# A change to a kernel

A Trainium2 kernel in raw Bass for eight cores. Each change is traced through the code before it is run; then its result is given, and at the end why.

## The inputs

From the reference program:

~~~python
kernel_name = 'mk_adaln_d2_jaxref_r8_92a024'
~~~

The reference program's inputs, by name, type and shape, before any split over the cores:

~~~text
L0_attn_x: float32 [2, 1024, 256]
L0_attn_W_DKV: float32 [256, 64]
L0_attn_b_DKV: float32 [64]
L0_attn_W_DQ: float32 [256, 64]
L0_attn_b_DQ: float32 [64]
L0_attn_W_UK: float32 [64, 256]
L0_attn_b_UK: float32 [256]
L0_attn_W_UV: float32 [64, 256]
L0_attn_b_UV: float32 [256]
L0_attn_W_UQ: float32 [64, 256]
L0_attn_b_UQ: float32 [256]
L0_attn_W_KR: float32 [256, 16]
L0_attn_b_KR: float32 [16]
L0_attn_W_QR: float32 [256, 16]
L0_attn_b_QR: float32 [16]
L0_attn_W_O: float32 [256, 256]
L0_attn_b_O: float32 [256]
L0_ffn_gate_w: float32 [32, 256]
L0_ffn_w_gate: float32 [32, 256, 96]
L0_ffn_w_up: float32 [32, 256, 96]
L0_ffn_w_down: float32 [32, 96, 256]
L0_c: float32 [2, 256]
L0_wmod: float32 [256, 1536]
L1_attn_wq: float32 [256, 256]
L1_attn_bq: float32 [256]
L1_attn_wk: float32 [256, 256]
L1_attn_bk: float32 [256]
L1_attn_wv: float32 [256, 256]
L1_attn_bv: float32 [256]
L1_attn_wo: float32 [256, 256]
L1_attn_bo: float32 [256]
L1_ffn_w_gate: float32 [256, 8]
L1_ffn_w_gate_up: float32 [8, 256, 256]
L1_ffn_w_down: float32 [8, 128, 256]
L1_ffn_w_sh_gate_up: float32 [256, 1024]
L1_ffn_w_sh_down: float32 [512, 256]
L1_c: float32 [2, 256]
L1_wmod: float32 [256, 1536]
~~~

## The kernel

This version passes the check below. Parts that the changes do not touch are left out, as marked.

~~~python
from contextlib import ExitStack
import numpy as np
import concourse.bass as bass
from concourse import mybir
F32 = mybir.dt.float32
I32 = mybir.dt.int32
F16 = mybir.dt.float16
BF16 = mybir.dt.bfloat16
ALU = mybir.AluOpType
ACT = mybir.ActivationFunctionType
AX = mybir.AxisListType
CORES = 8
P = 128
B, S, D = 2, 1024, 256
OWN = B * S // CORES
NT, NO = S // P, OWN // P
CH = 512
NC, CT = S // CH, CH // P
KT = D // P
H, DH = 16, 16
G, HG = 4, 4
# ... lines 22 to 25 left out
E1, I1, TOP1, ISH = 8, 128, 2, 512
NF0 = E0 * I0 // P
NF1 = (E1 * I1 + ISH) // P
NSH = ISH // P
WT = 3 * D
VH = DH + 1
VW = H * VH + 16
KVW = D + 2 * (P + 1)
EPS = 1e-5
ROOT_BITS = 0x5F3759DF - (1 << 22) - (1 << 31)
SHIFT_A, SCALE_A, SHIFT_B, SCALE_B = range(4)
HALVES = 2 * G
STEPS = HALVES * NT
UNITS = CT * HG
MAXIMA = HALVES * UNITS
ROW_AT = 6
AFTER = {1: [("values", 0)], 7: [("project", 1, 0)], 11: [("project", 1, 1)], 15: [("values", 1), ("project", 2, 0),
# ... lines 43 to 49 stand in the diff
FREED = [(g + 1) * 2 * HG * S // (4 * WT) for g in range(G)]
def build(nc, a, out):
    with ExitStack() as ctx:
        def sb(name, shape, dt=F32):
            return ctx.enter_context(nc.sbuf_tensor(name, shape, dt))
        def sem(name):
            return ctx.enter_context(nc.semaphore(name))
        psum = ctx.enter_context(nc.psum_tensor("psum", [P, 8 * 512], F32))
        bank = [psum[:, i * 512:(i + 1) * 512] for i in range(8)]
# ... lines 59 to 64 left out
        O_HT = max(O_UP + 2048, O_W1 + (NF1 + 2) * 2 * WT * 2)
        O_XH = O_HT + KT * S * 4
        O_ACT = O_XH + 2 * CT * D * 4
# ... lines 68 to 77 left out
        hT = part(O_HT, KT * S).rearrange("p (k t) -> p k t", k=KT)
# ... lines 79 to 88 left out
        W1 = part(O_W1, (NF1 + 2) * 2 * WT, F16).rearrange("p (j h n) -> p j h n", j=NF1 + 2, h=2)
        O_L1 = CT * KVW * 4 + 64
        kv1 = part(0, CT * KVW).rearrange("p (t n) -> p t n", t=CT)
        wo1 = part(O_L1, KT * D).rearrange("p (k n) -> p k n", k=KT)
        wos1 = part(O_L1 + 2048, KT * D).rearrange("p (k n) -> p k n", k=KT)
        bo1 = part(O_L1 + 6144, D)
        tmpc = xh[:, 1, 0:KT, :]
        tmpa = part(O_L1 + 9216, CT * D)
# ... lines 97 to 102 stand in the diff
        lat16 = part(O_ACT, 2 * 2 * 2 * CH, F16)[0:LK].rearrange("p (c s h t) -> p c s h t", c=2, s=2, h=2)
        probs = shared[:, :].rearrange("p (r i t) -> p r i t", r=2, i=HG)
        hhi = part(O_ACT, KT * S, F16).rearrange("p (k t) -> p k t", k=KT)
        hlo = part(O_ACT + 4096, KT * S, F16).rearrange("p (k t) -> p k t", k=KT)
        wgu = part(O_ACT + 8192, 2 * CH).rearrange("p (e t) -> p e t", e=2)
        ahi = shared[:, 0:2 * CH].bitcast(F16).rearrange("p (e t) -> p e t", e=4)
        alo = shared[:, 2 * CH:4 * CH].bitcast(F16).rearrange("p (e t) -> p e t", e=4)
# ... lines 110 to 118 left out
        kv0 = small[:, 0:CT * KVW].rearrange("p (t n) -> p t n", t=CT)
        bkv = small[:, CT * KVW:CT * KVW + 2 * D]
# ... lines 121 to 131 left out
        st6 = sb("st6", [P, NT, 6])
# ... lines 133 to 139 left out
        qT = wsel[:, 0:KT * OWN].rearrange("p (k t) -> p k t", k=KT)
# ... lines 141 to 146 left out
        ident = sb("ident", [P, P])
# ... lines 148 to 155 left out
        gw1 = sb("gw1", [P, KT, E1])
        bq = sb("bq", [P, KT])
        eps = sb("eps", [P, 1])
        mv = sb("mv", [P, NT, 2])
        sd = sb("sd", [P, NT])
        rs = sb("rs", [P, NT])
# ... lines 162 to 173 stand in the diff
            apart = O_CTX // 2 + (2 * g + (1, 1, 0)[k]) * S - key
            return a16[:, key:key + 2 * apart].rearrange("p (o n) -> p o n", o=2)[:, :, 0:S]
        def ctx_cols(g, lo, n):
            off = (O_CTX + g * 4 * S) // 4 + lo
            return arena[:, off:off + n]
        ld_c, ld_ident, ld_const, ld_gw = sem("ld_c"), sem("ld_ident"), sem("ld_const"), sem("ld_gw")
        ld_wd, ld_up = sem("ld_wd"), sem("ld_up")
        ld_minus = [sem(f"ld_minus{k}") for k in range(2)]
        ld_onehot = sem("ld_onehot")
        st_routing, ld_wbc = sem("st_routing"), [sem(f"ld_wbc{k}") for k in range(AHEAD)]
        ld_mod = [sem(f"ld_mod{l}") for l in range(3)]
        ld_x = [sem(f"ld_x{c}") for c in range(NC)]
        zeros_ready, gps_ready, gate_raw = sem("zeros_ready"), sem("gps_ready"), sem("gate_raw")
        ld_modcols, row_copied = sem("ld_modcols"), sem("row_copied")
        ld_wo, ld_selB, ld_l1, ld_bkv = sem("ld_wo"), sem("ld_selB"), sem("ld_l1"), sem("ld_bkv")
        const_ready, sc_ready, scb_ready, modps_ready, mod_ready = (
            sem("const_ready"), sem("sc_ready"), sem("scb_ready"), sem("modps_ready"), sem("mod_ready"))
        dve_self, pool_self = sem("dve_self"), sem("pool_self")
        ln_var, ln_sd, xh_ready, tr_done, hT_ready, h32_ready, hhi_ready, hlo_ready = (
            sem("ln_var"), sem("ln_sd"), sem("xh_ready"), sem("tr_done"), sem("hT_ready"),
            sem("h32_ready"), sem("hhi_ready"), sem("hlo_ready"))
        latps_ready, lat_ready, lat_hi, lat_lo, up_split, up_ready, hi_done, lo_done, vps_ready, v_done, pool_init = (
            sem("latps_ready"), sem("lat_ready"), sem("lat_hi"), sem("lat_lo"), sem("up_split"), sem("up_ready"),
            sem("hi_done"), sem("lo_done"), sem("vps_ready"), sem("v_done"), sem("pool_init"))
        stack_ld = [sem(f"stack_ld{g}") for g in range(G)]
        max_ready, max_free, m_ready, mps_ready, mT_ready, mrow_ld = (
            sem("max_ready"), sem("max_free"), sem("m_ready"), sem("mps_ready"), sem("mT_ready"), sem("mrow_ld"))
        s_ready, exp_done, pv_done, pv_copied = sem("s_ready"), sem("exp_done"), sem("pv_done"), sem("pv_copied")
        ld_sums, rsum_ready, ld_rT, rb_ready, norm_done, wos_ready, op_ready, x_new = (
            [sem(f"ld_sums{c}") for c in range(NC)], sem("rsum_ready"), [sem(f"ld_rT{c}") for c in range(NC)],
            sem("rb_ready"), sem("norm_done"), sem("wos_ready"), sem("op_ready"), sem("x_new"))
        lg_ready, lgs_ready, e_ready, route_ready, wtr_done, wT_ready = (
            sem("lg_ready"), sem("lgs_ready"), sem("e_ready"), sem("route_ready"), sem("wtr_done"), sem("wT_ready"))
        ld_stage, w_split, w_hi = [sem(f"ld_stage{n}") for n in range(2)], sem("w_split"), sem("w_hi")
        moe = [dict((n, sem(f"{n}{l}")) for n in ("g_ready", "silu_done", "u_ready", "wb_ready", "u_read", "wgu_done",
                                                  "hi_ready", "a_ready", "down_done", "y_read"))
               for l in range(2)]
# ... lines 211 to 216 stand in the diff
        out_done = sem("out_done")
        def halves_before(n, c):
            return KT * (piece(n, c) - NC)
# ... lines 220 to 222 left out
        def tiles(n, c):
            return CT if n < 2 or (n, c) == (2, 0) else NO
        def first_tile(n, c):
            return CT + NO * (c - 1) if n == 2 and c else CT * c
        def tiles_through(n, c):
            return sum(tiles(*at) for at in PIECES[:piece(n, c) + 1])
        def tr_bank(n, c, k):
# ... lines 230 to 237 stand in the diff
            return 0 if h == 0 else (h - 1) * 32 + (ROW_AT + 1) * HG + h
        slots = [("project", 0, 0), ("project", 0, 1)]
        for m in range(MAXIMA):
# ... lines 241 to 259 left out
        SD2, TR2, KV2, Q2 = 4, 7, 11, 15
        block = ctx.enter_context(nc.Block())
        @block.sync
        def _(sp):
            sp.dma_start(cT[:, :], a["cT"]).then_inc(ld_c, 16)
            sp.dma_start(wmod[:, 0, :, 0:2 * D], a["wmod0"][:, :, 0:2 * D]).then_inc(ld_mod[0], 16)
            sp.dma_start(x[:, CT:NT, :], a["x"][CH:S, :].rearrange("(n p) d -> p n d", p=P)).then_inc(ld_x[1], 16)
            sp.wait_ge(ld_up, 3 * 16)
            sp.dma_start(wmod[:, 0, :, 2 * D:6 * D], a["wmod0"][:, :, 2 * D:6 * D]).then_inc(ld_mod[1], 16)
            sp.dma_start(wmod[:, 1], a["wmod1"]).then_inc(ld_mod[2], 16)
            for dst, src in ((bd[:, :], a["bd"]), (bd8[:, :], a["bd8"])):
                sp.dma_start(dst, src).then_inc(ld_const, 16)
# ... lines 272 to 275 left out
            def load_sums(c):
                sp.wait_ge(pv_copied, G * (c + 1))
                for g in range(G):
                    sp.dma_start(sums[32 * g:32 * (g + 1), c, :],
                                 ctx_cols(g, c * CH, CH)[DH:P:32, :]).then_inc(ld_sums[c], 16)
            def load_reciprocals(c):
                sp.wait_ge(rsum_ready, c + 1)
                for k in range(3):
                    sp.dma_start(rT[k * H:(k + 1) * H, c, :], sparts[:, c, k, :]).then_inc(ld_rT[c], 16)
            for g in range(G):
                sp.wait_ge(hi_done, 4 * (g + 1))
                if g == 2:
                    sp.wait_ge(gps_ready, 2)
                    sp.wait_ge(row_copied, 3)
                if g == 3:
                    sp.wait_ge(mrow_ld, 2 * 16)
                load_stack(g, 0)
                sp.wait_ge(lo_done, 4 * (g + 1))
                load_stack(g, 1)
                load_stack(g, 2)
                if g == 0:
                    sp.wait_ge(row_copied, 3)
# ... lines 298 to 303 left out
            sp.wait_ge(wT_ready, NC)
            sp.dma_start(routing_d, wT).then_inc(st_routing, 16)
            sp.wait_ge(st_routing, 16)
            sp.wait_ge(moe[0]["wb_ready"], NF0)
            for j in range(NF0):
# ... lines 309 to 314 stand in the diff
                cut = e1 * I0 - j * P
# ... lines 316 to 324 stand in the diff
        @block.gpsimd
        def _(pool):
            v = nc.gpsimd
            v.memset(vals[:, :, :], 1.0).then_inc(pool_init, 1)
            pool.wait_ge(ld_x[0], 16)
            for dst, src in ((wd[:, :, :], a["wd"]), (b81[0:LK, :], a["b81"])):
                pool.dma_start(dst, src).then_inc(ld_wd, 16)
            pool.wait_ge(ld_x[1], 16)
            pool.dma_start(pe81, a["pe81"]).then_inc(ld_wd, 16)
            for dst, src in ((up32[0], a["wuq"]), (up32[1], a["wuk"]), (up32[2], a["wuv"])):
                pool.dma_start(dst, src).then_inc(ld_up, 16)
            for dst, src in ((gw0[:, :, :], a["gw0"]), (gw1[:, :, :], a["gw1"]), (bq[:, :], a["bq1"])):
                pool.dma_start(dst, src).then_inc(ld_gw, 16)
# ... lines 338 to 344 left out
            pool.wait_ge(latps_ready, 2 * NC)
# ... lines 346 to 365 left out
            for g in range(G):
                v.tensor_tensor(wos[:, g, :], wopad[:, g, :], gate[:, 0, 0, :], ALU.mult).then_inc(wos_ready, 1)
# ... lines 368 to 391 left out
            for n in range(PAIRS0 + PAIRS1):
                if n == 0 or n in FREED:
                    done = G + (FREED.index(n) + 1 if n else 0)
                    pool.wait_ge(pv_done, min(done + 1, HALVES) * NT)
                if n == PAIRS0:
                    pool.wait_ge(x_new, NT)
# ... lines 398 to 400 left out
            pool.wait_ge(ld_l1, 2 * 16)
            for k in range(KT):
                v.tensor_tensor(wos1[:, k, :], wo1[:, k, :], gate[:, 1, 0, :], ALU.mult).then_inc(wos_ready, 1)
            v.tensor_tensor(gate[:, 0, 0, :], bo1, gate[:, 1, 0, :], ALU.mult).then_inc(pool_self, 1)
            pool.wait_ge(pool_self, 15)
            pool.wait_ge(xh_ready, 2 * NT + CT)
            for t in range(NO):
                v.tensor_tensor(x[:, t, :], x[:, t, :], gate[:, 0, 0, :], ALU.add).then_inc(xb_ready, 1)
        @block.scalar
        def _(act):
            act.dma_start(x[:, 0:CT, :], a["x"][0:CH, :].rearrange("(n p) d -> p n d", p=P)).then_inc(ld_x[0], 16)
            act.dma_start(ident[:, :], a["ident"]).then_inc(ld_ident, 16)
# ... lines 413 to 416 left out
            def for_latents(c):
                for k in range(KT):
                    act.wait_ge(tr_done, KT * c + k + 1)
                    nc.scalar.activation(hT[:, k, c * CH:(c + 1) * CH], bank[tr_bank(0, c, k)], ACT.Identity,
                                         bias=modulation(0, SHIFT_A, k),
                                         scale=modulation(0, SCALE_A, k)).then_inc(hT_ready, 1)
            def high_halves(n, c, ks=range(KT)):
                l, kind = n // 2, (SCALE_A, SHIFT_A) if n % 2 == 0 else (SCALE_B, SHIFT_B)
                w, lo = tiles(n, c) * P, first_tile(n, c) * P
                for k in ks:
# ... lines 427 to 433 stand in the diff
                t0 = first_tile(n, c)
                t1 = t0 + tiles(n, c)
                act.wait_ge(ln_var, piece(n, c) + 1)
                nc.scalar.activation(sd[:, t0:t1], mv[:, t0:t1, 1], ACT.Sqrt, bias=eps[:, :]).then_inc(ln_sd, 1)
            def lat_cast(c, s_):
                act.wait_ge(lat_ready, 2 * c + s_ + 1)
                nc.scalar.activation(lat16[:, c, s_, 0, :], lat[:, c, s_, :], ACT.Copy).then_inc(lat_hi, 1)
# ... lines 441 to 449 left out
            def empty_slot(e):
                kind, *at = slots[e]
                if kind == "project":
                    g, c = at
                    for o, dst in enumerate((srcq, srck)):
                        act.wait_ge(up_ready, 2 * (2 * g + c) + o + 1)
                        nc.scalar.activation(dst[:, g, 0, c * CH:(c + 1) * CH], pair(e)[:, o * CH:(o + 1) * CH],
                                             ACT.Copy).then_inc(hi_done, 1)
                elif kind == "values":
                    act.wait_ge(pool_init, 1)
                    act.wait_ge(vps_ready, CT * (at[0] + 1))
                    for t in range(CT):
                        vt = vals[:, at[0] * CT + t, 0:H * VH].rearrange("p (h e) -> p h e", h=H)
                        src = pair(e)[:, t * D:(t + 1) * D].rearrange("p (h e) -> p h e", h=H)
                        nc.scalar.activation(vt[:, :, 0:DH], src, ACT.Copy).then_inc(v_done, 1)
            def max_row(h):
# ... lines 466 to 468 left out
                else:
                    act.wait_ge(latps_ready, 2 * NC)
                nc.scalar.activation(mT, bank[row_slot(h) % 3][0:HG, 0:CH // 2].bitcast(F16),
                                     ACT.Copy).then_inc(mT_ready, 1)
                q, g = divmod(h, G)
                act.wait_ge(mT_ready, h + 1)
                act.dma_start(qst[96:97, g, :, q * CH:(q + 1) * CH], mT).then_inc(mrow_ld, 16)
            def copy_context(h):
                q, g = divmod(h, G)
                act.wait_ge(pv_done, (h + 1) * NT)
                act.wait_ge(stack_ld[g], LOADS)
                nc.scalar.activation(ctx_cols(g, q * CH, CH), bank[3], ACT.Copy).then_inc(pv_copied, 1)
            def router_exp(n, n_exp, nt):
                act.wait_ge(lgs_ready, n + 1)
                nc.scalar.activation(prob[:, 0:nt, 0:n_exp], prob[:, 0:nt, 0:n_exp], ACT.Exp).then_inc(e_ready, 1)
            def router_out(n, n_exp, lo, nt):
                act.wait_ge(wtr_done, n + 1)
                if n == 1:
                    act.wait_ge(moe[0]["wb_ready"], NF0)
                    nc.scalar.activation(wT, bank[7][0:E0, 0:CH], ACT.Copy).then_inc(wT_ready, 1)
# ... lines 489 to 491 left out
                nc.scalar.activation(w3T[0:3 * n_exp, lo:lo + nt * P],
                                     bank[7][0:3 * n_exp, 0:nt * P // 2].bitcast(BF16), ACT.Copy).then_inc(wT_ready, 1)
            for e in range(BEFORE):
                empty_slot(e)
                if slots[e][0] == "maximum" and slots[e][1] in BESIDE[KT - 1::KT]:
                    k = BESIDE.index(slots[e][1]) // KT
                    if k < 3:
                        act.wait_ge(modps_ready, k + 2)
                        nc.scalar.activation(mod_row.rearrange("o (p n m) -> o p n m", p=P, n=3)[:, :, k, :],
                                             bank[(3, 0, 3)[k]][0:1, :].rearrange("o (p m) -> o p m", p=P),
                                             ACT.Copy).then_inc(row_copied, 1)
                    else:
                        act.wait_ge(gps_ready, k - 2)
                        nc.scalar.activation(gate[:, k - 3].rearrange("p a d -> p (a d)"), bank[k - 2],
                                             ACT.Copy).then_inc(gate_raw, 1)
                if e == ROW0:
                    max_row(0)
            act.wait_ge(lat_lo, 2 * NC)
            for n in range(STEPS):
# ... lines 511 to 513 left out
                for i in range(HG):
                    act.wait_ge(s_ready, n * HG + i + 1)
                    nc.scalar.activation(probs[:, r % 2, i, :], bank[score_slot(h, r, i) % 3], ACT.Exp,
                                         scale=DH ** -0.5).then_inc(exp_done, 1)
# ... lines 518 to 525 left out
                if r == ROW_AT and h < HALVES - 1:
                    max_row(h + 1)
                if n == TR0:
                    high_halves(1, 0, (0,))
# ... lines 530 to 538 stand in the diff
                z = bank[7][:, k * OWN:(k + 1) * OWN]
                nc.scalar.activation(qT[:, k, :], z, ACT.Relu, bias=bq[:, k:k + 1])
                nc.scalar.activation(tmpc[:, k, :], z, ACT.Exp, bias=bq[:, k:k + 1]).then_inc(eq_ready, 1)
            def experts(l, nf, n_chunks, w):
                s = moe[l]
                def cast(tau):
                    act.wait_ge(s["wgu_done"], tau + 1)
                    if tau >= 4:
                        act.wait_ge(s["down_done"], tau - 3)
                    nc.scalar.activation(ahi[:, tau % 4, 0:w], wgu[:, tau % 2, 0:w],
                                         ACT.Copy).then_inc(s["hi_ready"], 1)
                for tau in range(n_chunks * nf):
                    act.wait_ge(s["g_ready"], tau + 1)
                    if tau >= 2:
                        act.wait_ge(s["wgu_done"], tau - 1)
                    nc.scalar.activation(sil[:, tau % 2, 0:w], bank[2 + tau % 2][:, 0:w],
                                         ACT.Silu).then_inc(s["silu_done"], 1)
                    if l == 1 and tau == 3:
# ... lines 557 to 564 stand in the diff
                        if tau == SD1:
                            norm_sd(1, 1)
                        if tau == TR1:
                            high_halves(1, 1)
                        if tau == EXP1:
                            router_exp(1, E0, CT)
                        if tau == WT1:
                            router_out(1, E0, CH, CT)
                        if tau == nf + SD2:
                            norm_sd(2, 0)
                        if tau == nf + TR2:
# ... lines 576 to 592 stand in the diff
                                     bank[4 + t % 2][:, 0:D].rearrange("p (k t) -> p k t", k=KT),
# ... lines 594 to 599 stand in the diff
            mm = nc.tensor.matmul
            def modulate(at, n):
                l, m = divmod(n, 8)
                for k in range(KT):
                    ins = mm(at, wmod[:, l, k, m * P:(m + 1) * P], sc[:, k, l:l + 1],
                             start=(k == 0), stop=(k == KT - 1))
                return ins
            def norm_tr(n, c):
                pe.wait_ge(xh_ready, tiles_through(n, c))
# ... lines 609 to 615 stand in the diff
                for k in range(KT):
                    ins = mm(bank[4 + 2 * c + s_][0:LK, :], wd[:, k, s_ * LK:(s_ + 1) * LK],
                             hT[:, k, c * CH:(c + 1) * CH], start=(k == 0), stop=(k == KT - 1))
                ins.then_inc(latps_ready, 1)
            PASSES = ((0, 0), (0, 1), (1, 0))
            def project(ps, g, c):
                for s_ in range(2):
# ... lines 623 to 655 left out
            def fill_slot(e):
                if e >= 2:
                    kind, *at = slots[e - 2]
                    if kind == "project":
                        pe.wait_ge(lo_done, 2 * (2 * at[0] + at[1] + 1))
# ... lines 661 to 671 left out
            def keep_clock(operand, b, n):
                for _ in range(n):
                    mm(bank[b], operand[:, 0:P], operand[:, 0:CH], start=True, stop=True)
# ... lines 675 to 779 left out
            for n in range(STEPS):
# ... lines 781 to 812 left out
                    for g in range(2 * (n - SPREAD0), 2 * (n - SPREAD0) + 2):
                        spread(0, g, 4 + g)
                if n == TR0:
# ... lines 816 to 825 stand in the diff
                    for o, (k, wh, h) in enumerate(terms1):
                        ins = mm(bank[b][:, m * OWN:(m + 1) * OWN],
# ... lines 828 to 836 stand in the diff
                                 start=(n == 0), stop=(n == NT - 1))
                        if n == NT - 1:
                            ins.then_inc(kvb_ps, 1)
            def experts(l, W, nf, n_chunks, w):
                s = moe[l]
                ct = w // P
# ... lines 843 to 869 left out
                def routing(c, j):
# ... lines 871 to 878 left out
                    if j == (0, NSH)[l]:
                        pe.wait_ge(wT_ready, (c, NC)[l] + 1)
# ... lines 881 to 907 left out
                def next_layer(j):
# ... lines 909 to 911 left out
                    if 0 <= n < CT:
                        if n == 0:
                            pe.wait_ge(hlo_ready, KT * (NC + 1))
                            pe.wait_ge(w_split, PAIRS0 + PAIRS1)
                        if n >= 2:
                            pe.wait_ge(kv_done, n - 1)
                        keys_values(n, 6 + n % 2)
                    if j == Q2:
                        pe.wait_ge(kv_done, CT)
                        queries(7)
                def down(c, j):
                    tau = c * nf + j
                    pe.wait_ge(s["a_ready"], tau + 1)
                    if j == 0 and c:
                        pe.wait_ge(s["y_read"], ct // 2 * c)
# ... lines 927 to 933 left out
                    ins.then_inc(s["down_done"], 1)
                for tau in range(n_chunks * nf + 2):
# ... lines 936 to 940 left out
                    if l == 0 and tau == 0:
                        router(0, E0, ct)
                    if l == 1 and tau == 3:
                        router(2, E1, ct)
                    if tau < n_chunks * nf:
                        routing(c, j)
                    if tau >= 2:
# ... lines 948 to 976 stand in the diff
                    ins = nc.tensor.transpose(bank[4 + n % 2][:, k * P:(k + 1) * P], o_tok(n, k), ident[:, :])
                ins.then_inc(otr_done, 1)
            pe.wait_ge(wos_ready, G + KT)
            for n in range(NO):
                pe.wait_ge(oT_ready, n + 1)
                for k in range(KT):
                    ins = mm(bank[6 + n % 2][:, 0:D], qT[:, k, n * P:(n + 1) * P], wos1[:, k, :],
# ... lines 984 to 987 left out
            pe.wait_ge(x_new, 2 * NT + NO)
# ... lines 989 to 991 left out
        def _(dve):
            v = nc.vector
            own = [0]
            def step(ins):
                own[0] += 1
                ins.then_inc(dve_self, 1)
                dve.wait_ge(dve_self, own[0])
            v.memset(hhi[:, 0, :], 0.0).then_inc(zeros_ready, 1)
            step(v.memset(eps[:, :], EPS))
            def stats(n, c):
                t0 = first_tile(n, c)
                t1 = t0 + tiles(n, c)
                for t in range(t0, t1):
                    ins = v.bn_stats(st6[:, t, :], x[:, t, :])
                step(ins)
                for t in range(t0, t1):
                    ins = v.bn_aggr(mv[:, t, :], st6[:, t, :])
                ins.then_inc(ln_var, 1)
                if (n, c) == (1, 0):
                    dve.wait_ge(ln_var, piece(n, c) + 1)
# ... lines 1012 to 1019 left out
            def xhat(n, c):
                t0 = first_tile(n, c)
                cols = slice(t0, t0 + tiles(n, c))
                if (n, c) == (1, 0):
                    inverse_root(cols)
                else:
                    dve.wait_ge(ln_sd, piece(n, c) + 1 - (1 if n else 0))
                    step(v.reciprocal(rs[:, cols], sd[:, cols]))
                for m in range(t0, t0 + tiles(n, c)):
                    v.tensor_scalar(xh[:, m // CT, m % CT, :], x[:, m, :], mv[:, m, 0:1], rs[:, m:m + 1], ALU.subtract,
                                    ALU.mult).then_inc(xh_ready, 1)
            def one_more(n0, n1):
                cols = mod[:, :, :].rearrange("p l m -> p (l m)")[:, 4 * n0:4 * n1]
                scale = cols.rearrange("p (n s k) -> p n s k", s=2, k=KT)[:, :, 1, :]
# ... lines 1034 to 1042 left out
            def empty_slot(e):
                kind, *at = slots[e]
                ps = pair(e)
# ... lines 1046 to 1097 left out
            v.tensor_copy(id16[:, :], ident[:, :]).then_inc(const_ready, 1)
# ... lines 1099 to 1105 left out
            def normalise(c, g, b):
                dve.wait_ge(rb_ready, c * G + g + 1)
                z = ctx_cols(g, c * CH, CH)
                v.tensor_tensor(z, bank[b], z, ALU.mult).then_inc(norm_done, 1)
            def residual(n, b):
                dve.wait_ge(op_ready, n + 1)
                v.tensor_tensor(x[:, n, :], bank[b][:, 0:D], x[:, n, :], ALU.add).then_inc(x_new, 1)
            def modulated(n, c):
                l, kind = n // 2, (SCALE_A, SHIFT_A) if n % 2 == 0 else (SCALE_B, SHIFT_B)
                w, lo = tiles(n, c) * P, first_tile(n, c) * P
                for o, k in enumerate((1, 0)):
                    dve.wait_ge(tr_done, KT * piece(n, c) + k + 1)
# ... lines 1118 to 1124 stand in the diff
                cols = slice(lo, lo + tiles(n, c) * P)
                dve.wait_ge(h32_ready, halves_before(n, c) + KT)
                for k in range(KT):
                    dve.wait_ge(hhi_ready, halves_before(n, c) + k + 1)
                    v.tensor_tensor(hlo[:, k, cols], hT[:, k, cols], hhi[:, k, cols],
# ... lines 1130 to 1156 left out
            def router_weights(n, n_exp, nt):
# ... lines 1158 to 1167 left out
                for k in range(3):
# ... lines 1169 to 1172 left out
                    else:
                        step(ins)
                        step(v.tensor_tensor(pr, pr, part3, ALU.subtract))
            def keys_values(n, b):
                dve.wait_ge(ld_bkv, 16)
                dve.wait_ge(kvps_ready, n + 1)
                v.tensor_tensor(kv_tile(n)[:, 0:D], bank[b][:, 0:D], bkv[:, 0:D], ALU.add)
# ... lines 1180 to 1188 stand in the diff
                dve.wait_ge(eq_ready, k + 1)
                v.scalar_tensor_tensor(qT[:, k, :], tmpc[:, k, :], 1.0, qT[:, k, :], ALU.min,
                                       ALU.add).then_inc(q_ready, 1)
            def experts(l, nf, n_chunks, w):
                s = moe[l]
                ct = w // P
                def low(tau):
                    dve.wait_ge(s["hi_ready"], tau + 1)
                    v.tensor_tensor(alo[:, tau % 4, 0:w], wgu[:, tau % 2, 0:w], ahi[:, tau % 4, 0:w],
                                    ALU.subtract).then_inc(s["a_ready"], 1)
                def add_experts(c, through, left, count):
                    dve.wait_ge(s[left], count)
                    dve.wait_ge(s["down_done"], (c + 1) * nf)
                    def gated(k):
                        g2 = gate[:, l, 1, :].unsqueeze(1).to_broadcast([P, 2, D])
                        v.tensor_tensor(through[:, k, :].rearrange("p (t d) -> p t d", t=2),
                                        bank[k].rearrange("p (t d) -> p t d", t=2), g2,
                                        ALU.mult).then_inc(s["y_read"], 1)
                    def added(k):
                        xc = x[:, c * ct + 2 * k:c * ct + 2 * k + 2, :]
# ... lines 1209 to 1221 stand in the diff
                    dve.wait_ge(s["y_read"], (c + 1) * ct // 2)
                    for k in range(ct // 2):
                        added(k)
                    if l == 0:
                        dve.wait_ge(x_new, NT + (c + 1) * ct)
                        stats(2, c)
                def next_layer(j):
                    if j == SD2 + 1:
                        xhat(2, 0)
                    if j == TR2:
                        modulated(2, 0)
                    if j == TR2 + 1:
                        low_halves(2, 0)
# ... lines 1235 to 1244 stand in the diff
                        for o in range(2):
                            reciprocal_part(1, 2 * (tau - RECIP1) + o)
                    if SPREAD1 <= tau < SPREAD1 + G:
# ... lines 1248 to 1250 left out
                    if tau == OUT1 + CT - 1:
                        dve.wait_ge(x_new, NT)
# ... lines 1253 to 1265 left out
                for tau in range(n_chunks * nf):
# ... lines 1267 to 1271 left out
                    if not routed and tau >= 2:
                        dve.wait_ge(s["a_ready"], tau - 1)
                    if routed:
                        v.tensor_tensor(gu[:, e, 0:w], bank[4][:, 0:w], sil[:, e, 0:w], ALU.mult).then_inc(s["u_read"], 1)
                    else:
                        v.tensor_tensor(wgu[:, e, 0:w], bank[4][:, 0:w], sil[:, e, 0:w],
                                        ALU.mult).then_inc(s["wgu_done"], 1)
# ... lines 1279 to 1284 left out
                    if routed:
                        weight = bank[5][:, 0:w]
                        if c:
                            dve.wait_ge(ld_wbc[j % AHEAD], 2 * 16 * (j // AHEAD + 1))
# ... lines 1289 to 1292 left out
                        v.tensor_tensor(wgu[:, e, 0:w], weight, gu[:, e, 0:w],
                                        ALU.mult).then_inc(s["wgu_done"], 1)
# ... lines 1295 to 1307 left out
            dve.wait_ge(x_new, CT)
            stats(1, 0)
            xhat(1, 0)
            modulated(1, 0)
            low_halves(1, 0)
            router_logits(0, E0, CT, 6)
# ... lines 1314 to 1334 stand in the diff
                dve.wait_ge(kvb_ps, hh + 1)
                v.tensor_tensor(kvb[:, hh, 0:P], bank[hh][:, 0:P], bd[:, :], ALU.mult)
                v.tensor_scalar(kvb[:, hh, P:P + 8], bd8[:, :], bank[hh][:, P:P + 1], None,
# ... lines 1338 to 1344 stand in the diff
                for hh in range(2):
                    r8 = red[:, 1, hh * 8:(hh + 1) * 8].unsqueeze(2).to_broadcast([P, 8, DH])
                    ins = v.tensor_tensor(o_tok(n, hh).rearrange("p (h e) -> p h e", h=8),
                                          ps[:, hh, 0:P].rearrange("p (h e) -> p h e", h=8), r8, ALU.mult)
                ins.then_inc(o_ready, 1)
            dve.wait_ge(xb_ready, NO)
# ... lines 1351 to 1358 stand in the diff
            router_logits(2, E1, NO, 6)
            experts(1, NF1, 1, OWN)
def constants():
# ... lines 1362 to 1364 left out
    onehot = np.zeros((3 * E0, E0 * I0 // 2 + E1 * P // 2), np.float32)
    for k in range(3):
        for e in range(E0):
            onehot[k * E0 + e, e * I0 // 2:(e + 1) * I0 // 2] = ones_bf16
        for e in range(E1):
            lo = E0 * I0 // 2 + e * P // 2
# ... lines 1371 to 1388 left out
def layout(f):
# ... lines 1390 to 1415 left out
    def moe(g, u, dn):
# ... lines 1417 to 1431 left out
    d["wo1"] = ktiles(f["L1_attn_wo"].T)
# ... lines 1433 to 1457 left out
~~~

## The check

Each version is built for the chip and then run in the instruction-level simulator with its race detector on. The run must end, and the outputs must be finite and agree with the reference within bounds. A version can fail by a data race, a semaphore race, a deadlock, NaN or inf, wrong values, a read of memory that it has not written, or a refusal by the build. The simulator fills memory that was never written with NaN and refuses most reads of bytes that still belong to an earlier tile.

## Change 1, to the kernel above

~~~diff
--- before.py
+++ after.py
@@ -43,7 +43,7 @@
                                                                              ("project", 2, 1)],
          31: [("project", 3, 0), ("project", 3, 1)]}
 AHEAD = 3
-BKV_AT = 7
+BKV_AT, WO_AT, ONES_AT = 7, 12, 9
 BESIDE = (2, 4, 5, 6, 8, 9, 10, 12, 13, 14)
 FIRST, RATE = 7 * HG - 2, 11
 PAIRS0, PAIRS1 = NF0 // 2, NF1 // 2 + 1
@@ -97,6 +97,9 @@
         tmpb = part(O_L1 + 13312, CT * D)
         kvb = part(O_L1 + 17408, 2 * 136).rearrange("p (h n) -> p h n", h=2)
         assert O_L1 + 17408 + 2 * 136 * 4 <= O_W1
+        W0_BELOW = -(-(O_L1 + 7168) // (2 * WT * 2))
+        KV1_BELOW = -(-O_L1 // (2 * WT * 2))
+        assert W0_BELOW <= WO_AT - AHEAD and KV1_BELOW <= ONES_AT - 2
         x = sb("x", [P, NT, D])
         shared = sb("shared", [P, 4096])
         lat = shared[0:LK, 0:2 * 2 * CH].rearrange("p (c s t) -> p c s t", c=2, s=2)
@@ -162,12 +165,14 @@
         red = sb("red", [P, 2, H])
         def o_tok(n, k):
             return tmpa[:, n * D + k * P:n * D + (k + 1) * P]
+        KV_BANK = (4, 5, 2, 3)
+        def kv_psum(t0, n):
+            b = KV_BANK[t0]
+            return psum[:, b * 512:(b + n) * 512].rearrange("p (t n) -> p t n", t=n)
         def kv_tile(n):
             return (kv1 if n // CT else kv0)[:, n % CT]
-        def key_pair(c, k):
-            keys = (kv1 if c else kv0)[:, 2 * k:2 * k + 2, 0:D]
-            place = tmpb[:, 2 * k * D:2 * (k + 1) * D] if c else hT[:, k, CH:2 * CH]
-            return keys, place.rearrange("p (t d) -> p t d", t=2)
+        def key_pair(k):
+            return kv0[:, 2 * k:2 * k + 2, 0:D], hT[:, k, CH:2 * CH].rearrange("p (t d) -> p t d", t=2)
         def key_and_query(g, i, k):
             a16 = arena[i * QK:(i + 1) * QK, :].bitcast(F16)
             key = O_SRCK // 2 + (2 * g + (0, 1, 0)[k]) * S
@@ -211,6 +216,7 @@
         kvps_ready, kv_done, qps_ready, ek_ready, eq_ready, k_ready, q_ready = (
             sem("kvps_ready"), sem("kv_done"), sem("qps_ready"), sem("ek_ready"), sem("eq_ready"), sem("k_ready"),
             sem("q_ready"))
+        v1_ready = sem("v1_ready")
         kvb_ps, kvb_ready, num_ready, o_ready, otr_done, oT_ready, xb_ready = (
             sem("kvb_ps"), sem("kvb_ready"), sem("num_ready"), sem("o_ready"), sem("otr_done"), sem("oT_ready"),
             sem("xb_ready"))
@@ -230,8 +236,11 @@
             if n == 1:
                 return 6 + k if c else 4 + k
             if n == 2:
-                return (6, 2, 6)[c] + k
+                return 6 + k
             return 2 * c + k
+        def tr_out(n, c, k):
+            at = NO * P if (n, c) == (2, 2) else 0
+            return bank[tr_bank(n, c, k)][:, at:at + tiles(n, c) * P]
         def score_slot(h, r, i):
             return h * 32 + r * HG + i + (h + 1) + (1 if r > ROW_AT and h < HALVES - 1 else 0)
         def row_slot(h):
@@ -309,6 +318,10 @@
                 if j == BKV_AT:
                     sp.wait_ge(w_split, PAIRS0 + PAIRS1)
                     sp.dma_start(bkv, a["bkv1"]).then_inc(ld_bkv, 16)
+                if j == WO_AT:
+                    sp.wait_ge(moe[0]["down_done"], NF0 + W0_BELOW)
+                    for dst, s_ in ((wo1[:, :, :], a["wo1"]), (bo1, a["bo1"])):
+                        sp.dma_start(dst, s_).then_inc(ld_l1, 16)
                 if j >= AHEAD:
                     sp.wait_ge(moe[0]["wgu_done"], NF0 + j - AHEAD + 1)
                 e0, e1 = j * P // I0, (j * P + P - 1) // I0
@@ -316,9 +329,6 @@
                 for p0, p1, e in ((0, cut, e0), (cut, P, e1)):
                     sp.dma_start(wbc[p0:p1, j % AHEAD, :],
                                  routing_d[e:e + 1, :].to_broadcast([p1 - p0, CH])).then_inc(ld_wbc[j % AHEAD], 16)
-            sp.wait_ge(moe[0]["down_done"], NC * NF0)
-            for dst, s_ in ((wo1[:, :, :], a["wo1"]), (bo1, a["bo1"])):
-                sp.dma_start(dst, s_).then_inc(ld_l1, 16)
             sp.wait_ge(x_new, 2 * NT + 2 * NO)
             sp.dma_start(out.rearrange("(n p) d -> p n d", p=P), x[:, 0:NO, :]).then_inc(out_done, 16)
             sp.wait_ge(out_done, 16)
@@ -427,7 +437,7 @@
                     act.wait_ge(tr_done, KT * piece(n, c) + k + 1)
                     if k:
                         act.wait_ge(h32_ready, halves_before(n, c) + k)
-                    nc.scalar.activation(hhi[:, k, lo:lo + w], bank[tr_bank(n, c, k)][:, 0:w], ACT.Identity,
+                    nc.scalar.activation(hhi[:, k, lo:lo + w], tr_out(n, c, k), ACT.Identity,
                                          bias=modulation(l, kind[1], k),
                                          scale=modulation(l, kind[0], k)).then_inc(hhi_ready, 1)
             def norm_sd(n, c):
@@ -530,9 +540,9 @@
                 if n == EXP0:
                     router_exp(0, E0, CT)
             copy_context(HALVES - 1)
-            def key_exp(c, k):
-                keys, place = key_pair(c, k)
-                act.wait_ge(kv_done, c * CT + 2 * (k + 1))
+            def key_exp(k):
+                keys, place = key_pair(k)
+                act.wait_ge(kv_done, 2 * (k + 1))
                 nc.scalar.activation(place, keys, ACT.Exp).then_inc(ek_ready, 1)
             def query_features(k):
                 act.wait_ge(qps_ready, 1)
@@ -557,8 +567,6 @@
                         router_out(2, E1, 0, NO)
                     if tau >= 1:
                         cast(tau - 1)
-                    if l == 1 and tau == 1:
-                        router_exp(2, E1, NO)
                     if l == 0:
                         if tau == 0:
                             router_out(0, E0, 0, CT)
@@ -576,17 +584,24 @@
                             high_halves(2, 0)
                         if tau == nf + Q2:
                             for k in range(2):
-                                key_exp(0, k)
+                                key_exp(k)
                             for k in range(KT):
                                 query_features(k)
                 cast(n_chunks * nf - 1)
             experts(0, NF0, NC, CH)
             norm_sd(2, 1)
+            high_halves(2, 1, (0,))
             norm_sd(2, 2)
-            high_halves(2, 1)
+            high_halves(2, 1, (1,))
+            nc.scalar.activation(red[:, 0, 0:1], eps[:, :], ACT.Exp)
             high_halves(2, 2)
-            for k in range(2):
-                key_exp(1, k)
+            for t, n in ((0, 2), (2, 1), (3, 1)):
+                act.wait_ge(kvps_ready, CT + t + n)
+                nc.scalar.activation(tmpb[:, t * D:(t + n) * D].rearrange("p (t d) -> p t d", t=n),
+                                     kv_psum(t, n)[:, :, 0:D], ACT.Exp).then_inc(ek_ready, 1)
+                nc.scalar.activation(kv1[:, t:t + n, D:KVW].rearrange("p t (h e) -> p t h e", h=2)[:, :, :, 0:P],
+                                     kv_psum(t, n)[:, :, D:2 * D].rearrange("p t (h e) -> p t h e", h=2),
+                                     ACT.Copy).then_inc(v1_ready, 1)
             for t in range(NO):
                 act.wait_ge(otr_done, t + 1)
                 nc.scalar.activation(qT[:, :, t * P:(t + 1) * P],
@@ -594,6 +609,7 @@
                                      ACT.Copy).then_inc(oT_ready, 1)
             norm_sd(3, 0)
             high_halves(3, 0)
+            router_exp(2, E1, NO)
             experts(1, NF1, 1, OWN)
         @block.tensor
         def _(pe):
@@ -609,7 +625,7 @@
                 for k in range(KT):
                     for t in range(tiles(n, c)):
                         m = first_tile(n, c) + t
-                        ins = nc.tensor.transpose(bank[tr_bank(n, c, k)][:, t * P:(t + 1) * P],
+                        ins = nc.tensor.transpose(tr_out(n, c, k)[:, t * P:(t + 1) * P],
                                                   xh[:, m // CT, m % CT, k * P:(k + 1) * P], ident[:, :])
                     ins.then_inc(tr_done, 1)
             def latent(c, s_):
@@ -816,10 +832,12 @@
                     norm_tr(1, 0)
             values(STEPS - 1)
             terms1 = [(k, wh, h) for k in range(KT) for wh, h in ((0, hhi), (0, hlo), (1, hhi))]
+            def biases(b):
+                mm(bank[b], ident[:, :], bkv[:, :], start=True, stop=False)
             def keys_values(n, b):
                 for o, (k, wh, h) in enumerate(terms1):
                     ins = mm(bank[b], h[:, k, n * P:(n + 1) * P], W1[:, NF1 + k, wh, 0:2 * D],
-                             start=(o == 0), stop=(o == len(terms1) - 1))
+                             start=(n < CT and o == 0), stop=(o == len(terms1) - 1))
                 ins.then_inc(kvps_ready, 1)
             def queries(b):
                 for m in range(KT):
@@ -828,9 +846,8 @@
                                  W1[:, NF1 + k, wh, 2 * D + m * P:2 * D + (m + 1) * P],
                                  h[:, k, 0:OWN], start=(o == 0), stop=(o == len(terms1) - 1))
                 ins.then_inc(qps_ready, 1)
-            def keys_values_sum(c, k):
-                pe.wait_ge(k_ready, 2 * c + k + 1)
-                for n in range(c * CT + 2 * k, c * CT + 2 * k + 2):
+            def keys_values_sum(n0, n1):
+                for n in range(n0, n1):
                     for hh in range(2):
                         o = D + hh * (P + 1)
                         ins = mm(bank[hh][:, 0:P + 1], kv_tile(n)[:, hh * P:(hh + 1) * P], kv_tile(n)[:, o:o + P + 1],
@@ -948,29 +965,34 @@
                         down(*divmod(tau - 2, nf))
             pe.wait_ge(exp_done, STEPS * HG)
             experts(0, W0, NF0, NC, CH)
-            keep_clock(W1[:, 0, 0, :], 6, 16)
+            pe.wait_ge(ld_bkv, 16)
+            pe.wait_ge(moe[0]["a_ready"], NC * NF0)
+            for t in range(CT):
+                biases(KV_BANK[t])
+            pe.wait_ge(q_ready, KT)
             norm_tr(2, 1)
             pe.wait_ge(moe[0]["y_read"], NC * CT // 2)
-            for k in range(2):
-                keys_values_sum(0, k)
+            pe.wait_ge(k_ready, 2)
+            keys_values_sum(0, CT)
             pe.wait_ge(hlo_ready, halves_before(2, 1) + KT)
-            keys_values(CT, 4)
+            keys_values(CT, KV_BANK[0])
             norm_tr(2, 2)
-            keys_values(CT + 1, 5)
-            keep_clock(W1[:, 0, 0, :], 2, 4)
+            keys_values(CT + 1, KV_BANK[1])
             pe.wait_ge(hlo_ready, halves_before(2, 2) + KT)
             for t in range(2, CT):
-                keys_values(CT + t, 4 + t)
-            keys_values_sum(1, 0)
-            keep_clock(W1[:, 0, 0, :], 2, 4)
-            keys_values_sum(1, 1)
-            pe.wait_ge(kvb_ready, 2)
-            pe.wait_ge(q_ready, KT)
-            for n in range(NO):
-                for hh in range(2):
-                    ins = mm(bank[n][:, hh * D:hh * D + 136], qT[:, hh, n * P:(n + 1) * P], kvb[:, hh, :],
+                keys_values(CT + t, KV_BANK[t])
+            for done, (n0, n1) in enumerate(((CT, CT + 2), (CT + 2, CT + 3), (CT + 3, CT + 4))):
+                pe.wait_ge(k_ready, 2 + done + 1)
+                keys_values_sum(n0, n1)
+                if done == 0:
+                    keep_clock(W1[:, 0, 0, :], 6, 3)
+            for hh in range(2):
+                pe.wait_ge(kvb_ready, hh + 1)
+                for n in range(NO):
+                    ins = mm(bank[6 + n][:, hh * D:hh * D + 136], qT[:, hh, n * P:(n + 1) * P], kvb[:, hh, :],
                              start=True, stop=True)
-                ins.then_inc(num_ready, 1)
+                    if hh:
+                        ins.then_inc(num_ready, 1)
             for n in range(NO):
                 pe.wait_ge(o_ready, n + 1)
                 for k in range(KT):
@@ -1118,7 +1140,7 @@
                     if o:
                         dve.wait_ge(hhi_ready, halves_before(n, c) + o)
                     scale, shift = (mod[:, l, 2 * i + k:2 * i + k + 1] for i in kind)
-                    v.tensor_scalar(hT[:, k, lo:lo + w], bank[tr_bank(n, c, k)][:, 0:w], scale, shift, ALU.mult,
+                    v.tensor_scalar(hT[:, k, lo:lo + w], tr_out(n, c, k), scale, shift, ALU.mult,
                                     ALU.add).then_inc(h32_ready, 1)
             def low_halves(n, c):
                 lo = first_tile(n, c) * P
@@ -1180,9 +1202,9 @@
                 dst = kv_tile(n)[:, D:KVW].rearrange("p (h e) -> p h e", h=2)[:, :, 0:P]
                 v.tensor_tensor(dst, bank[b][:, D:2 * D].rearrange("p (h e) -> p h e", h=2),
                                 bkv[:, D:2 * D].rearrange("p (h e) -> p h e", h=2), ALU.add).then_inc(kv_done, 1)
-            def key_features(c, k):
-                keys, place = key_pair(c, k)
-                dve.wait_ge(ek_ready, 2 * c + k + 1)
+            def key_features(k):
+                keys, place = key_pair(k)
+                dve.wait_ge(ek_ready, k + 1)
                 step(v.tensor_scalar(place, place, 1.0, None, ALU.min))
                 v.scalar_tensor_tensor(keys, keys, 0.0, place, ALU.max, ALU.add).then_inc(k_ready, 1)
             def query_features(k):
@@ -1209,13 +1231,17 @@
                         v.tensor_tensor(xc, through[:, k, :].rearrange("p (t d) -> p t d", t=2), xc,
                                         ALU.add).then_inc(x_new, 2)
                     if l == 0 and c == 1:
-                        for k in range(ct // 2):
-                            gated(k)
-                            dve.wait_ge(s["y_read"], c * ct // 2 + k + 1)
-                            added(k)
-                            if k == 0:
-                                dve.wait_ge(x_new, NT + c * ct + 2)
-                                stats(2, 1)
+                        gated(0)
+                        dve.wait_ge(s["y_read"], c * ct // 2 + 1)
+                        added(0)
+                        dve.wait_ge(x_new, NT + c * ct + 2)
+                        stats(2, 1)
+                        gated(1)
+                        xhat(2, 1)
+                        dve.wait_ge(s["y_read"], c * ct // 2 + 2)
+                        added(1)
+                        dve.wait_ge(x_new, 2 * NT)
+                        stats(2, 2)
                         return
                     for k in range(ct // 2):
                         gated(k)
@@ -1235,10 +1261,13 @@
                     if j == KV2 - 1:
                         dve.wait_ge(w_split, PAIRS0 + PAIRS1)
                         step(v.memset(kv0[:, :, D + P:KVW:P + 1], 1.0))
+                    if j == ONES_AT:
+                        dve.wait_ge(s["down_done"], nf + KV1_BELOW)
+                        step(v.memset(kv1[:, :, D + P:KVW:P + 1], 1.0))
                     if KV2 <= j < KV2 + CT:
                         keys_values(j - KV2, 6 + (j - KV2) % 2)
                     if Q2 < j <= Q2 + 2:
-                        key_features(0, j - Q2 - 1)
+                        key_features(j - Q2 - 1)
                         query_features(j - Q2 - 1)
                 def second_chunk(tau):
                     if RECIP1 <= tau < RECIP1 + 3:
@@ -1314,21 +1343,18 @@
             router_largest(0, E0, TOP0, CT)
             router_weights(0, E0, CT)
             experts(0, NF0, NC, CH)
-            step(v.memset(kv1[:, :, D + P:KVW:P + 1], 1.0))
-            xhat(2, 1)
-            dve.wait_ge(x_new, 2 * NT)
-            stats(2, 2)
             modulated(2, 1)
             low_halves(2, 1)
             xhat(2, 2)
-            keys_values(CT, 4)
             modulated(2, 2)
             low_halves(2, 2)
-            keys_values(CT + 1, 5)
-            key_features(1, 0)
-            for t in range(2, CT):
-                keys_values(CT + t, 4 + t)
-            key_features(1, 1)
+            for done, (t, n) in enumerate(((0, 2), (2, 1), (3, 1))):
+                place = tmpb[:, t * D:(t + n) * D].rearrange("p (t d) -> p t d", t=n)
+                dve.wait_ge(ek_ready, 2 + done + 1)
+                step(v.tensor_scalar(place, place, 1.0, None, ALU.min))
+                dve.wait_ge(v1_ready, done + 1)
+                v.scalar_tensor_tensor(kv1[:, t:t + n, 0:D], kv_psum(t, n)[:, :, 0:D], 0.0, place, ALU.max,
+                                       ALU.add).then_inc(k_ready, 1)
             dve.wait_ge(ld_const, 32)
             dve.wait_ge(w_split, PAIRS0 + PAIRS1)
             for hh in range(2):
@@ -1338,7 +1364,7 @@
                                 ALU.mult).then_inc(kvb_ready, 1)
             for n in range(NO):
                 dve.wait_ge(num_ready, n + 1)
-                ps = bank[n].rearrange("p (h e) -> p h e", h=2)
+                ps = bank[6 + n].rearrange("p (h e) -> p h e", h=2)
                 step(v.tensor_scalar(red[:, 0, :].rearrange("p (h e) -> p h e", h=2), ps[:, :, P:P + 8], 1e-8,
                                      None, ALU.add))
                 step(v.reciprocal(red[:, 1, :], red[:, 0, :]))
@@ -1351,8 +1377,12 @@
             for n in range(NO):
                 dve.wait_ge(op_ready, NT + n + 1)
                 v.tensor_tensor(x[:, n, :], bank[6 + n % 2][:, 0:D], x[:, n, :], ALU.add).then_inc(x_new, 1)
-            dve.wait_ge(x_new, 2 * NT + NO)
-            stats(3, 0)
+                dve.wait_ge(x_new, 2 * NT + n + 1)
+                last = v.bn_stats(st6[:, n, :], x[:, n, :])
+            step(last)
+            for n in range(NO):
+                last = v.bn_aggr(mv[:, n, :], st6[:, n, :])
+            last.then_inc(ln_var, 1)
             xhat(3, 0)
             modulated(3, 0)
             low_halves(3, 0)
~~~

### Trace

1. Hunks in order.
- Constants WO_AT=12, ONES_AT=9. Bounds W0_BELOW and KV1_BELOW with an assert.
- `KV_BANK=(4,5,2,3)` and `kv_psum`. `key_pair` loses its chunk argument.
- New semaphore `v1_ready`. `tr_bank` for n=2 is always 6+k, and `tr_out` puts (2,2) at column 256.
- The SP loads of wo1 and bo1 move into chunk 1.
- ACT: `high_halves(2,1)` is split around `norm_sd(2,2)`. A dummy Exp goes into `red`. Exp and V copies come straight from PSUM. `router_exp(2)` comes before the experts.
- PE: biases are seeded in four banks, KV matmuls accumulate, sums are regrouped, and numerators go to banks 6 and 7.
- DVE: `add_experts(1)` is reordered, the ones memset moves earlier, key features read PSUM, and the final statistics are interleaved.

2. Early wo1/bo1 load. KVW=256+258=514, so kv1 is 4·514·4=8224 bytes and O_L1=8288. A weight row is 2·768·2=3072 bytes. O_L1+7168=15456, so W0_BELOW=6, and KV1_BELOW=ceil(8288/3072)=3. The assert reads 6<=9 and 3<=7, so it holds. wo1 covers 8288..10336, wos1 10336..12384 and bo1 14432..15456, all inside rows 0..5 if W0 begins at byte 0 (that line is left out). `sp.wait_ge(moe[0]["down_done"], NF0 + W0_BELOW)` means rows 0..5 have had their chunk-1 down. PE matmuls complete in order, so earlier reads are over too. At j=12 this wait needs only six downs of chunk 1, and SP has already supplied the rows they use. No cycle.

3. Pool can now run early after `ld_l1`. wos1 lies below 15456. The x additions wait `xh_ready >= 2*NT+CT` = 20, reached only after xhat(2,0) has read x[0:4]. Chunk 1's `added` touches tiles 4..7, while Pool touches 0 and 1. Disjoint.

4. Ones memset at j=9. It writes columns 384 and 513 of kv1 after `down_done >= nf+3`. DVE at j=9 has already produced the lows for the first rows of chunk 1, so PE can reach that count. ACT's later V copy writes columns 256..383 and 385..512, not the ones. The order is sound.

5. DVE `add_experts(1)`. gated(0), added(0) raise x_new to 8+4+2=14, which is exactly the wait. stats(2,1) covers tiles 4 and 5. Then gated(1) and xhat(2,1). Does xhat wait on something behind it? It needs ln_sd from `norm_sd(2,1)`, which ACT issues right after its last cast. No cycle. It writes xh[:,1,0:2], the same bytes as tmpc. DVE's own query_features read tmpc earlier, and ACT's writes there were observed through eq_ready. Whether `through` aliases xh is left out. The `left` semaphore suggests an expert buffer, but no printed line shows which. added(1) brings x_new to 16, matching `2*NT`.

6. Splitting `high_halves(2,1)`. ACT reads bank 6 (k=0) while DVE reads bank 7 (k=1). Each then waits for the other through h32_ready and hhi_ready before swapping. `norm_sd(2,2)` in between needs stats(2,2), which DVE issues before modulated(2,1). Nothing is circular, and no bank is shared at one time.

7. Banks 6 and 7 for norm_tr(2,1). Old readers are keys_values 2 and 3 and the query activations. `kv_done >= CT` was waited at Q2, and `q_ready >= KT` is now waited before the transposes, which also covers ACT through eq_ready. norm_tr(2,2) follows `hlo_ready` for (2,1), which DVE raises after both h32 and hhi. The fresh writes at column 256 therefore meet no reader.

8. Bias seeding. bkv is [P,512], and ident as stationary gives bkv itself. `start=True` sets the bits over the full bank. Are banks 4, 5, 2, 3 free? `a_ready >= NC*NF0` comes after the last wgu, and so after silu's reads and DVE's reads. Later starts before accumulation hit only banks 6, 7, 0 and 1, and the two bank-2 keep_clock calls are gone. As the Trainium skill's PSUM page states, `first_mm` clears only its own bank, so the seed survives. keys_values with n>=4 uses start False, accumulating onto a seed written by the PE. Correct by that rule.

9. Consumption of KV banks. ACT waits 4+0+2=6, 4+2+1=7, 4+3+1=8 on kvps_ready. First trip: Exp reads banks 4 and 5 while PE writes 2, then 3. Second trip: ACT reads 2 while PE may write 3. Could ACT's V copy meet DVE's read of banks 4 and 5? DVE waits ek_ready 3, does the min in SBUF, then `dve.wait_ge(v1_ready, done + 1)`, so the copy is finished. That line separates them. The final op has one PSUM input plus SBUF place, which is legal. k_ready goes 3, 4, 5 and PE waits 3, 4, 5, while v1_ready transitively covers V.

10. Sums in banks 0 and 1 start at n=0, after y_read=4 shows every gated read done, and continue to n=7 raising kvb_ps. keep_clock goes to bank 6, whose (2,2) readers finished by hlo_ready.

11. Numerators. hh=0 writes columns 0..135 of banks 6 and 7, and hh=1 writes 256..391. The second start clears bits, not data, and neither accumulates. num_ready 1 follows bank 6's second write, while the next write is to bank 7. Output projections reuse 6 and 7 only after PE has waited both o_ready counts. Transposes into 4 and 5 follow the same waits.

12. Dummy Exp to `red`. eps was written at the start. DVE overwrites `red` after waiting on later ACT increments, and the Trainium skill calls ScalarE's queue strict FIFO. No stale overwrite.

13. `router_exp(2)` before ACT's experts. It needs lgs_ready 3 from DVE router_logits, which DVE issues before its own experts. Does PE's `router` at tau 3 supply the logits? DVE would then already block while PE's down(0,0) at tau 2 waits a_ready, so `router` must be the later weight transpose. The logits' own PE lines are left out. Since DVE cannot enter its experts without them, they precede any PE wait on DVE expert work. A PE wait on silu_done first arises at bank reuse around tau 2, and the logits likely come before it. ACT's earlier wait therefore adds no cycle.

14. Final statistics. x_new 17 and 18 are waited before each bn_stats. `step(last)` precedes bn_aggr, with one ln_var increment as stats gave. SP's final wait stays at 18.

15. Weighing. No fault was found in the printed lines. The riskiest new access is the shared ACT/DVE reading of banks 4 and 5, closed by the `v1_ready` wait. The residual risk is in unseen lines: W0's base, the `through` buffer and the logits' place on PE. The forecast is a pass.

Verdict before the run: it passes the check (chance of passing: 83 in 100).

### Result

The version passed the check. It also gave the right result on a Trainium2 chip.

## Why change 1 passed

A near version failed with a data race:

~~~text
PsumBankConflict: PSUM bank conflict (core 0): DVE READ(psum) and the earlier Activation READ(psum) both use PSUM bank 4, partitions 0-31, and nothing orders them: the earlier instruction is Activation instruction #446 and engine DVE is only synchronized with Activation instructions through #445.
Prior Instruction I-1663 : ACT Activation out=[dt.float32@arena_set+256:[[36352, 128], [514, 2], [129, 2], [1, 128]]] in=[dt.float32@psum_set+2304:[[4096, 128], [512, 2], [1, 256]], 0, 1, 0] func=ActivationFunctionType.Copy  update:S[v1_ready]++1
[cut]
~~~

From that version to this one:

~~~diff
--- before.py
+++ after.py
@@ -984,5 +984,4 @@
             for done, (n0, n1) in enumerate(((CT, CT + 2), (CT + 2, CT + 3), (CT + 3, CT + 4))):
                 pe.wait_ge(k_ready, 2 + done + 1)
-                pe.wait_ge(v1_ready, done + 1)
                 keys_values_sum(n0, n1)
                 if done == 0:
@@ -991,5 +990,5 @@
                 pe.wait_ge(kvb_ready, hh + 1)
                 for n in range(NO):
-                    ins = mm(bank[n][:, hh * D:hh * D + 136], qT[:, hh, n * P:(n + 1) * P], kvb[:, hh, :],
+                    ins = mm(bank[6 + n][:, hh * D:hh * D + 136], qT[:, hh, n * P:(n + 1) * P], kvb[:, hh, :],
                              start=True, stop=True)
                     if hh:
@@ -1354,4 +1353,5 @@
                 dve.wait_ge(ek_ready, 2 + done + 1)
                 step(v.tensor_scalar(place, place, 1.0, None, ALU.min))
+                dve.wait_ge(v1_ready, done + 1)
                 v.scalar_tensor_tensor(kv1[:, t:t + n, 0:D], kv_psum(t, n)[:, :, 0:D], 0.0, place, ALU.max,
                                        ALU.add).then_inc(k_ready, 1)
@@ -1365,5 +1365,5 @@
             for n in range(NO):
                 dve.wait_ge(num_ready, n + 1)
-                ps = bank[n].rearrange("p (h e) -> p h e", h=2)
+                ps = bank[6 + n].rearrange("p (h e) -> p h e", h=2)
                 step(v.tensor_scalar(red[:, 0, :].rearrange("p (h e) -> p h e", h=2), ps[:, :, P:P + 8], 1e-8,
                                      None, ALU.add))
~~~

The easiest place to break is the new double reading of the key/value banks. ACT reads `kv_psum(t, n)` twice, an Exp that raises `ek_ready` and a V copy that raises `v1_ready`. DVE then reads the same banks in `scalar_tensor_tensor`. The near version had only `dve.wait_ge(ek_ready, 2 + done + 1)` before that read. Its message names ACT #446, a Copy from psum+2304 (4·512+256, so banks 4 and 5) with `update:S[v1_ready]`, and says DVE is synchronized only through #445, likely the Exp. The printed part does not name the DVE instruction, but the first trip's `scalar_tensor_tensor` is the DVE read of bank 4 that follows that wait; the `min` before it touches only SBUF. The PSUM page's rule decides: two engines on one bank and quadrant collide, reads against reads and disjoint columns included. Here `dve.wait_ge(v1_ready, done + 1)` orders them, and PE's `k_ready` wait then covers the V columns too.

The near version also put the numerators in `bank[n]`. With `hh` outermost, PE would write banks 0 and 1 after `kvb_ready` 1, while DVE may still read bank 1 for `kvb[:, 1]`. Here `bank[6 + n]` avoids that. No printed message shows this second conflict. The simulator and the chip run both passed this version; the near version's chip result is not run.

The trace in hindsight. The forecast was right. Step 9 decided it: it asked about ACT's V copy against DVE's read and closed it with the `v1_ready` wait, the line the near version lacked.

Step 14 is false: "SP's final wait stays at 18"; it is 2·NT+2·NO = 16+4 = 20, and 18 is PE's wait. Step 11 is false in "Transposes into 4 and 5 follow the same waits": the first, into bank 4, follows `o_ready` 1 only. Step 11 also missed why banks 6 and 7 are needed: DVE's read of bank 1 for the second `kvb`.

Steps 2 (W0's base), 5 (`through`) and 13 (logits on PE, `silu_done` around tau 2) rested on left-out lines or a guess; the pass settles that none of these breaks the check.

To carry over. When a change makes two engines read a matmul result straight from PSUM, check that every read by one engine, not only the first, is waited for before the other touches that bank. When an outer loop is swapped so writes start earlier, check which banks are still being read.
